# A change to a kernel

A Trainium2 kernel in raw Bass. Each change is traced through the code before it is run; then its result is given, and at the end why.

## The inputs

From the reference program:

~~~python
kernel_name = 'mk_gps_d1_gnn_r8_0c7856'
~~~

The reference program's inputs, by name, type and shape:

~~~text
x: float32 [1250, 1024]
src: int32 [40000]
dst: int32 [40000]
L0_gnn_W: float32 [1024, 1024]
L0_gnn_b: float32 [1024]
L0_mix_w_qkv: float32 [1024, 3072]
L0_mix_b_qkv: float32 [3072]
L0_mix_w_proj: float32 [1024, 1024]
L0_mix_b_proj: float32 [1024]
L0_ffn_w_gate: float32 [384, 1024]
L0_ffn_w_up: float32 [384, 1024]
L0_ffn_w_down: float32 [1024, 384]
~~~

## The kernel

This version passes the check below. Parts that the changes do not touch are left out, as marked.

~~~python
from contextlib import ExitStack
import concourse.bass as bass
from concourse import mybir
F32 = mybir.dt.float32
F32R = mybir.dt.float32r
F16 = mybir.dt.float16
BF16 = mybir.dt.bfloat16
I32 = mybir.dt.int32
ALU = mybir.AluOpType
ACT = mybir.ActivationFunctionType
AX = mybir.AxisListType
ds = bass.ds
# ... lines 13 to 16 left out
def gps_layer(nc, x, src, dst, w_gnn, b_gnn, w_qkv, b_qkv, w_proj, b_proj, w_gate, w_up, w_down, out):
    N, D = x.shape
    P = 125
    T = N // P
    KD = D // 128
    E = src.shape[0]
    Q = 4
    G = E // (P * Q)
    HC = 512
    NH, HD = 16, 64
    HK = HC // 2
    NPAIR = NH // 2
    I = w_up.shape[0]
    KI = I // 128
    CW = 418
    CS = (N - CW) // 2
    NC = 3
# ... lines 34 to 48 left out
    def pack(at, end, *tensors):
        made = []
        for name, shape, dt in tensors:
            made.append(place(name, shape, dt, at))
            at += size(shape, dt)
        assert at <= end, (tensors[0][0], at - end)
        return made
    RX = region(T * D * 4)
    R1 = region(T * D * 4)
    R2 = region(T * D * 4)
    RA = region(size([P, T, N], F32))
    RW = region(2 * KD * HC * 4)
    end = top[0]
# ... lines 62 to 73 stand in the diff
    (xTh, xTl, RK, L) = pack(R2, RW,
        ("xTh", [128, KD, N], F32R), ("xTl", [128, KD, N], F32R),
        ("RK", [128, 2, 2, HC], F32),
        ("L", [128, NPAIR // 2, 128], F32))
    (WAh, WAl) = pack(RW, end, ("WAh", [128, KD, HC], F32R), ("WAl", [128, KD, HC], F32R))
# ... lines 79 to 89 stand in the diff
        ("tmp", [P, 4, HK], F32))
    (Q0h, Q0l) = pack(RX, R1, ("Q0h", [128, NPAIR // 2, N], F32R), ("Q0l", [128, NPAIR // 2, N], F32R))
    (Q1h, Q1l) = pack(R1, R2, ("Q1h", [128, NPAIR // 2, N], F32R), ("Q1l", [128, NPAIR // 2, N], F32R))
    QS = [(Q0h, Q0l), (Q1h, Q1l)]
    (Q0u, Q0v) = pack(RX, R1, ("Q0u", [128, NPAIR // 2, N], F32), ("Q0v", [128, NPAIR // 2, N], F32))
    (Q1u, Q1v) = pack(R1, R2, ("Q1u", [128, NPAIR // 2, N], F32), ("Q1v", [128, NPAIR // 2, N], F32))
    QF = [(Q0u, Q0v), (Q1u, Q1v)]
    (MBh, MBl, xs, bp) = pack(R2, RA, ("MBh", [128, NPAIR, HC], F32R), ("MBl", [128, NPAIR, HC], F32R),
        ("xs", [P, 3, HC], F32), ("bp", [P, HC], F32))
    MS = [(place("MAh", [128, NPAIR, HC], F32R, RW), place("MAl", [128, NPAIR, HC], F32R, RW + KD * HC * 4)), (MBh, MBl)]
    Ar = place("Ar", [P, T, N], F32R, RA)
    X1 = place("X1", [P, T, D], F32, R2)
    HS = [pack(r, r + T * D * 4, (f"hs{n}h", [P, T, HC], F32R), (f"hs{n}l", [P, T, HC], F32R)) for n, r in enumerate((RX, R1))]
    hr = place("hr", [P, 8, HC], F32, RW)
    x2 = place("x2", [P, T, D], F32, RX)
# ... lines 105 to 111 left out
    ident = place("ident", [128, 128], F32)
    KVB = place("KVB", [128, NPAIR, 128], F32)
    mask = place("mask", [128, 128], F32)
    ones = place("ones", [128, 2], F32)
    b8 = place("b8", [KD, 128], F32, R2 + 16384)
    bq = place("bq", [128, KD], F32)
# ... lines 118 to 122 left out
    bnd = place("bnd", [1, 3 * T + 2], I32)
# ... lines 124 to 128 left out
    A_d = nc.dram_tensor("A_d", [N, N], F32, kind="Internal").ap()
    h_d = nc.dram_tensor("h_d", [N, D], F32, kind="Internal").ap()
    y_d = nc.dram_tensor("y_d", [N, D], F32, kind="Internal").ap()
    W_d = nc.dram_tensor("W_d", [3, 2, 128, 3 * D], F32, kind="Internal").ap()
    s1 = small[0:P, 0:T]; negm = small[0:P, T:2 * T]; s2 = small[0:P, 2 * T:3 * T]
    rstd = small[0:P, 3 * T:4 * T]; nmr = small[0:P, 4 * T:5 * T]
    deg = small[0:P, 5 * T:6 * T]; dis = small[0:P, 6 * T:7 * T]
    mhalf = small[0:P, 7 * T:8 * T]
    var2 = small[0:P, 8 * T:9 * T]; rstd2 = small[0:P, 9 * T:10 * T]
    nmr2 = small[0:P, 10 * T:11 * T]; m2 = small[0:P, 11 * T:12 * T]
    amax = small[:, 120:140]
    gmax = small[:, 140:150]
    sc = small[:, 150:170]
# ... lines 142 to 149 stand in the diff
        bank = [ctx.enter_context(nc.psum_tensor(f"bank{i}", [128, 512], F32)) for i in range(8)]
        def sem(name):
            return ctx.enter_context(nc.semaphore(name))
        s_consts = sem("consts")
        s_ld_e = sem("ld_e")
        s_ld_x = sem("ld_x")
        s_ld_bq = sem("ld_bq")
        s_ef = sem("ef")
        s_cmm_ready = sem("cmm_ready")
        s_e_tr = sem("e_tr")
        s_eT_ready = sem("eT_ready")
        s_rng_mm = sem("rng_mm")
# ... lines 162 to 168 stand in the diff
        s_self_loops = sem("self_loops")
        s_d_acc = sem("d_acc")
        s_a_st = sem("a_st")
        s_deg_mm = sem("deg_mm")
        s_deg_cp = sem("deg_cp")
        s_dmax = sem("dmax")
        s_dmax_all = sem("dmax_all")
        s_flag = sem("flag")
# ... lines 177 to 181 left out
        s_xn_ready = sem("xn_ready")
        s_tr_mm = sem("tr_mm")
        s_tr_hi = sem("tr_hi")
        s_tr_lo = sem("tr_lo")
# ... lines 186 to 191 left out
        s_f_st = sem("f_st")
# ... lines 193 to 202 left out
        s_sp_lo = sem("sp_lo")
        s_ld_bk = sem("ld_bk")
        s_kv_free = sem("kv_free")
        s_kv_mm = sem("kv_mm")
        s_kv_raw = sem("kv_raw")
        s_kv_er = sem("kv_er")
        s_kv_ready = sem("kv_ready")
        s_kvt_mm = sem("kvt_mm")
        s_kvt_a = sem("kvt_a")
        s_kvt_d = sem("kvt_d")
        s_q_mm = sem("q_mm")
        s_q_e = sem("q_e")
        s_q_r = sem("q_r")
# ... lines 216 to 223 left out
        s_m_mm = sem("m_mm")
# ... lines 225 to 237 left out
        s_ld_x1 = sem("ld_x1")
# ... lines 239 to 280 left out
        s_ld_k = [s_ld_k0, s_ld_k1]
# ... lines 282 to 285 left out
        def cols(h):
            return slice(HC * h, HC * (h + 1))
        def f32(t):
            return t.bitcast(F32)
        @block.sync
        def _(sp):
            wk = w_qkv.rearrange("(k p) n -> p k n", p=128)
            wp = w_proj.rearrange("(k p) n -> p k n", p=128)
            for i, e in enumerate((dst, src)):
# ... lines 295 to 300 stand in the diff
            for n in range(GJ + FJ):
                f = n - GJ
                if f < 0:
                    to, rows = wr[:, n % 2, :], w_gnn[128 * n:128 * (n + 1), :]
                elif f < 3:
                    to, rows = fr[:, f % 2, :], down[:, D * f:D * (f + 1)]
# ... lines 307 to 332 stand in the diff
            sp.wait_ge(s_q_mm, NQ)
            sp.dma_start(bp[:], b_proj[cols(0)].partition_broadcast(P)).then_inc(s_ld_bp, 16)
            for i in range(3):
                sp.dma_start(xs[:, i, :], xt[i][:, cols(0)]).then_inc(s_xs[i], 16)
            sp.wait_ge(s_m_mm, 2 * NPAIR)
            sp.dma_start(Ar[:].bitcast(F32), A_d.rearrange("(t p) n -> p t n", p=P)).then_inc(s_ld_a, 16)
            def gnn_features(n):
                if n >= 8:
                    sp.wait_ge(s_hs_lo, n - 7)
                sp.dma_start(hr[:, n % 8, :], ht[n % T][:, cols(n // T)]).then_inc(s_hr[n % 8], 16)
            for i in range(3, 2 * T):
                if i == T:
                    sp.wait_ge(s_p_ev, T)
                    sp.dma_start(bp[:], b_proj[cols(1)].partition_broadcast(P)).then_inc(s_ld_bp, 16)
                if i == T + 4:
                    sp.wait_ge(s_p_mm, T)
                    for n in range(4):
                        sp.wait_ge(s_hst[n], 16 * 5)
                    for n in range(8):
                        gnn_features(n)
                sp.wait_ge(s_ys[i % 3], 16 * (i // 3))
                sp.dma_start(xs[:, i % 3, :], xt[i % T][:, cols(i // T)]).then_inc(s_xs[i % 3], 16)
# ... lines 355 to 363 stand in the diff
            sp.wait_ge(s_xq_mm, 3 * KD)
            for part, t in enumerate((Wgh, Wgl)):
                sp.dma_start(f32(t[:].rearrange("p k n -> p (k n)")), W_d[1, part]).then_inc(s_ld_wg, 16)
            sp.wait_ge(s_u_mm, 2 * KI * NC)
            for part, t in enumerate((Wdh, Wdl)):
                sp.dma_start(f32(t[:].rearrange("p k n -> p (k n)")), W_d[0, part]).then_inc(s_ld_wd, 16)
            ot = out.rearrange("(t p) d -> t p d", p=P)
            for t in range(T):
                sp.wait_ge(s_dn_ev, 2 * (t + 1))
                sp.dma_start(ot[t], X1[:, t, :]).then_inc(s_stored, 16)
            sp.wait_ge(s_stored, 16 * T)
        @block.gpsimd
        def _(pool):
# ... lines 377 to 393 left out
            const(pool.affine_select(out=ident[:], in_=ident[:], compare_op=ALU.not_equal, fill=1.0, base=0, pattern=[[-1, 128]], channel_multiplier=1))
# ... lines 395 to 400 left out
            pool.wait_ge(s_consts, CONSTS)
            pool.wait_ge(s_sum2, T)
            pool.tensor_scalar(s2, s2, 1.0 / D, 1e-5, ALU.mult, ALU.add).then_inc(s_pchain, 1)
            pool.wait_ge(s_pchain, 1)
            pool.tensor_tensor(rstd, s2, mhalf, ALU.pow).then_inc(s_pchain, 1)
# ... lines 406 to 422 stand in the diff
            pool.partition_all_reduce(gmax[:, 8:9], gmax[:, 9:10], 128, bass.bass_isa.ReduceOp.max).then_inc(s_dmax_all, 1)
            ht = h_d.rearrange("(t p) d -> t p d", p=P)
            for i in range(2 * T):
                pool.wait_ge(s_h_b, i + 1)
                pool.dma_start(ht[i % T][:, cols(i // T)], hst[:, i % 4, :]).then_inc(s_hst[i % 4], 16)
                n = AFTER.get(i, 0)
                if n >= GJ:
                    f = n - GJ
                    pool.wait_ge(s_wt_hi, 2 * (n + 1))
                    pool.wait_ge(s_wt_lo, 2 * (n + 1))
                    for part, t in enumerate((FSh, FSl)):
                        if f < 3:
                            to = W_d[0, part][:, D * f:D * (f + 1)].rearrange("p (k n) -> p k n", n=128)
                        else:
                            w, a = divmod(f - 3, KI)
                            to = W_d[1 + w, part].rearrange("p (k n) -> p k n", n=I)[:, :, 128 * a:128 * (a + 1)]
                        pool.dma_start(to, f32(t[:])).then_inc(s_f_st, 16)
            def lows(i):
                half, c, m = i // (4 * NC), i // 4 % NC, i % 4
# ... lines 442 to 445 left out
            for i in range(NQ):
                half, c, m = i // (4 * NC), i // 4 % NC, i % 4
# ... lines 448 to 467 left out
        def _(act):
            act.wait_ge(s_ld_x, 16)
            act.wait_ge(s_consts, CONSTS)
            for t in range(T):
                act.activation(xn[:, t, :], X[:, t, :], ACT.Copy, accum_out=s1[:, t:t + 1]).then_inc(s_sum1, 1)
            act.wait_ge(s_sum1, T)
            act.activation(negm, s1, ACT.Copy, scale=-1.0 / D).then_inc(s_mean1, 1)
            act.wait_ge(s_mean1, 1)
            for t in range(T):
                act.activation(xn[:, t, :], X[:, t, :], ACT.Square, bias=negm[:, t:t + 1], accum_out=s2[:, t:t + 1]).then_inc(s_sum2, 1)
            act.wait_ge(s_rstd_ready, 1)
            for t in range(T):
                act.activation(xn[:, t, :], X[:, t, :], ACT.Identity, scale=rstd[:, t:t + 1], bias=nmr[:, t:t + 1]).then_inc(s_xn_ready, 1)
            for t in range(T):
                act.wait_ge(s_a_mm, t + 1)
# ... lines 483 to 495 stand in the diff
                    b = 4 * (u % 2)
                    ps = bank[4 + u % 4][:, :].rearrange("p (k n) -> p k n", n=128)
                    act.wait_ge(s_wt_mm, u + 1)
                    if n < GJ:
                        h, a = divmod(n, 4)
                        act.activation(WS[1 - h][0][:, b:b + 4, 128 * a:128 * (a + 1)], ps, ACT.Copy).then_inc(s_wt_hi, 1)
                    else:
                        if u % 2 == 0 and n > GJ:
                            act.wait_ge(s_f_st, 32 * (n - GJ))
                        act.activation(FSh[:, b:b + 4, :], ps, ACT.Copy).then_inc(s_wt_hi, 1)
            def split_high(n, to, waits):
                act.wait_ge(s_ld_k[n % 2], waits)
                act.activation(WS[to][0][:, 2 * (n % 4):2 * (n % 4) + 2, :], RK[:, n % 2, :, :], ACT.Copy).then_inc(s_sp_hi, 1)
# ... lines 509 to 517 left out
            with act.Fori(0, 2) as jj:
                for par in range(2):
                    j = jj * 2 + par
                    for t in range(T):
# ... lines 522 to 525 left out
                        if t % 2 == 1 and t < 8:
                            kp = t // 2
# ... lines 528 to 538 left out
            def finish_query(i):
                half, c, m = i // (4 * NC), i // 4 % NC, i % 4
# ... lines 541 to 544 left out
            def query_high(i):
                half, c, m = i // (4 * NC), i // 4 % NC, i % 4
# ... lines 547 to 550 left out
            for i in range(NQ):
                half, c, m = i // (4 * NC), i // 4 % NC, i % 4
# ... lines 553 to 590 left out
            for g in range(2):
                for i in range(KI):
                    for c in range(NC):
                        o = (CW - CS) * (c > 0)
                        act.wait_ge(s_u_mm, n + 1)
                        act.activation((up, gate)[g][:, i, CS * c + o:CS * c + CW], bank[n % 4][:, o:CW], ACT.Copy, scale=sc[:, 0:1]).then_inc(s_u_ev, 1)
# ... lines 597 to 600 left out
            for k in range(KI):
                act.activation(oh[:, k, :], gate[:, k, :], ACT.Copy, bias=-MAGIC).then_inc(s_o_hi, 1)
        @block.vector
        def _(dve):
            dve.wait_ge(s_ld_e, 16 * 2)
            dve.wait_ge(s_consts, CONSTS)
            for i in range(2):
                dve.tensor_copy(Ef[:, i, :], Ei[:, i, :]).then_inc(s_ef, 1)
            dve.wait_ge(s_ef, 2)
            dve.tensor_reduce(cmm[:, 0:1], Ef[:, 0, :], AX.X, ALU.min).then_inc(s_cmm_ready, 1)
            dve.tensor_reduce(cmm[:, 1:2], Ef[:, 0, :], AX.X, ALU.max).then_inc(s_cmm_ready, 1)
# ... lines 612 to 617 stand in the diff
            dve.scalar_tensor_tensor(out=ov[:], in0=bank[1][0:T, 0:G], scalar=tb[:, 0:1], in1=ovt[:], op0=ALU.is_ge, op1=ALU.mult).then_inc(s_rng_ready, 1)
            dve.wait_ge(s_rng_ready, 2)
            dve.tensor_tensor(rev[:], ov[:], rev[:], ALU.mult).then_inc(s_rng_ready, 1)
            dve.tensor_tensor(gp1[:], ov[:], gp1[:], ALU.mult).then_inc(s_rng_ready, 1)
            dve.wait_ge(s_rng_ready, 4)
            dve.tensor_reduce(tl[:, 0:1], rev[:], AX.X, ALU.max).then_inc(s_rng_ready, 1)
            dve.tensor_reduce(tl[:, 1:2], gp1[:], AX.X, ALU.max).then_inc(s_rng_ready, 1)
            dve.wait_ge(s_rng_ready, 6)
            dve.tensor_scalar(tl[:, 2:3], tl[:, 0:1], -1.0, float(G), ALU.mult, ALU.add).then_inc(s_rng_ready, 1)
            dve.wait_ge(s_rng_ready, 7)
            dve.tensor_scalar(tl[:, 3:4], tl[:, 2:3], float(G - 2), None, ALU.min).then_inc(s_rng_ready, 1)
            dve.wait_ge(s_rng_ready, 8)
            dve.tensor_scalar(tl[:, 4:5], tl[:, 3:4], 2.0, None, ALU.add).then_inc(s_rng_ready, 1)
# ... lines 631 to 637 left out
            dve.tensor_tensor(ov[0:1, 0:T], ovt[0:1, 0:T], ovt[0:1, T:2 * T], ALU.subtract).then_inc(s_rng_ready, 1)
            dve.tensor_copy(bnd[0:1, T:3 * T], ovt[0:1, T:3 * T]).then_inc(s_bnd_ready, 1)
            dve.wait_ge(s_rng_ready, 13)
            dve.tensor_scalar(bnd[0:1, 0:T], ov[0:1, 0:T], float(G), None, ALU.add).then_inc(s_bnd_ready, 1)
            dve.wait_ge(s_bnd_ready, 2)
            dve.sem_inc(s_oh_free, Q)
            dve.sem_inc(s_a_ev, 2)
            dve.sem_inc(s_kvt_a, 4)
            dve.sem_inc(s_kvt_d, 2)
            dve.wait_ge(s_eT_ready, 2)
            with dve.Fori(0, T) as t:
                first = dve.value_load(bnd[0:1, ds(t, 1)], min_val=0, max_val=2 * G)
                begin = dve.value_load(bnd[0:1, ds(t + T, 1)], min_val=0, max_val=G * T)
                last = dve.value_load(bnd[0:1, ds(t + 2 * T, 1)], min_val=2, max_val=G * T)
                with dve.Fori(begin, last) as step:
# ... lines 653 to 675 stand in the diff
                i.then_inc(s_fq, 1)
                dve.wait_ge(s_fq, cq[0])
            def quantise_weight(n):
                w = fr[:, n % 2, :]
                w3 = w.rearrange("p (b e) -> p b e", e=BLK)
                dve.wait_ge(s_ld_j[n % 2], 16 * (n // 2 + 1))
                link(dve.tensor_reduce(wmx[:, 0, :], w3, AX.X, ALU.max, apply_absolute_value=True))
                link(dve.tensor_scalar(wmx[:, 0, :], wmx[:, 0, :], 1.0 / WMAX, FLOOR, ALU.mult, ALU.max))
                link(dve.reciprocal(wmx[:, 1, :], wmx[:, 0, :]))
                link(dve.tensor_tensor(w3, w3, wmx[:, 1, :].unsqueeze(2).to_broadcast([128, NB, BLK]), ALU.mult))
                link(dve.tensor_scalar(w, w, MAGIC, MAGIC, ALU.add, ALU.subtract))
                link(dve.tensor_scalar(w, w, WMAX, -WMAX - 1.0, ALU.min, ALU.max))
                link(dve.tensor_tensor(w3, w3, wmx[:, 0, :].unsqueeze(2).to_broadcast([128, NB, BLK]), ALU.mult))
            def low(n):
                for u in (2 * n, 2 * n + 1):
# ... lines 691 to 693 left out
                    if n < GJ:
                        h, a = divmod(n, 4)
                        at = (slice(0, 128), slice(b, b + 4), slice(128 * a, 128 * (a + 1)))
                        dve.tensor_tensor(WS[1 - h][1][at], ps, f32(WS[1 - h][0][at]), ALU.subtract).then_inc(s_wt_lo, 1)
                    else:
                        if u % 2 == 0 and n > GJ:
                            dve.wait_ge(s_f_st, 32 * (n - GJ))
                        dve.tensor_tensor(FSl[:, b:b + 4, :], ps, f32(FSh[:, b:b + 4, :]), ALU.subtract).then_inc(s_wt_lo, 1)
            def split_low(n, to):
                at = (slice(0, 128), slice(2 * (n % 4), 2 * (n % 4) + 2), slice(0, HC))
                dve.wait_ge(s_sp_hi, n + 1)
                dve.tensor_tensor(WS[to][1][at], RK[:, n % 2, :, :], f32(WS[to][0][at]), ALU.subtract).then_inc(s_sp_lo, 1)
            dve.wait_ge(s_ld_bg, 16)
            for n in range(4):
                low(n)
            for i in range(2 * T):
                h = i // T
                dve.wait_ge(s_h_mm, i + 1)
# ... lines 712 to 717 stand in the diff
                    if GJ <= n + 1 < GJ + FJ:
                        quantise_weight(n + 1)
                if i in SPLIT0:
                    split_low(SPLIT0[i], 1)
            dve.wait_ge(s_ld_bk, 16)
            dve.wait_ge(s_h_b, 2 * T)
            dve.sem_inc(s_kv_free, 5)
            dve.sem_inc(s_kv_ready, 2)
            with dve.Fori(0, 2) as jj:
                for par in range(2):
                    j = jj * 2 + par
                    for t in range(T + 1):
                        if t < T:
                            dve.wait_ge(s_kv_mm, j * T + t + 1)
                            dve.tensor_tensor(KV[:, t, 0:HK], bank[t % 5][0:P, 0:HK], bkv[:, ds(j * HK, HK)], ALU.add)
                            dve.tensor_tensor(KV[:, t, HK:HC], bank[t % 5][0:P, HK:HC], bkv[:, ds(j * HK + D, HK)], ALU.add).then_inc(s_kv_raw, 1)
# ... lines 734 to 738 left out
                        if t % 2 == 1 and t < 8:
                            kp = t // 2
# ... lines 741 to 748 left out
            def invert(i):
                half, c, m = i // (4 * NC), i // 4 % NC, i % 4
# ... lines 751 to 756 left out
            for i in range(NQ):
                half, c, m = i // (4 * NC), i // 4 % NC, i % 4
# ... lines 759 to 773 left out
            for i in range(2 * NPAIR):
                h, p = divmod(i, NPAIR)
                dve.wait_ge(s_m_hi, i + 1)
                dve.tensor_tensor(MS[h][1][:, p, :], bank[i % 4][:, :], f32(MS[h][0][:, p, :]), ALU.subtract).then_inc(s_m_lo, 1)
            for i in range(2 * T):
# ... lines 779 to 781 left out
                dve.tensor_tensor(xs[:, i % 3, :], bank[4 + i % 4][0:P, :], xs[:, i % 3, :], ALU.add).then_inc(s_p_x, 1)
# ... lines 783 to 785 left out
                dve.tensor_tensor(xs[:, i % 3, :], xs[:, i % 3, :], bp[:], ALU.add).then_inc(s_p_ev, 1)
            def features_low(n):
                h, t = divmod(n, T)
                dve.wait_ge(s_hs_hi, n + 1)
                dve.scalar_tensor_tensor(out=HS[h][1][:, t, :], in0=hr[:, n % 8, :], scalar=dis[:, t:t + 1], in1=f32(HS[h][0][:, t, :]), op0=ALU.mult, op1=ALU.subtract).then_inc(s_hs_lo, 1)
# ... lines 791 to 799 stand in the diff
                dve.scalar_tensor_tensor(out=X1[:, t, cols(h)], in0=bank[i % 4][0:P, :], scalar=dis[:, t:t + 1], in1=X1[:, t, cols(h)], op0=ALU.mult, op1=ALU.add).then_inc(s_g_ev, 1)
                if h == 1:
                    dve.wait_ge(s_g_ev, T + t + 1)
                    if t >= 1:
                        dve.wait_ge(s_bn2, 2 * t)
                    for q in range(2):
                        dve.bn_stats(bst[:, q, :], X1[:, t, cols(q)]).then_inc(s_st2, 1)
# ... lines 807 to 810 left out
                    dve.tensor_scalar(var2[:, t:t + 1], bag[:, 1:2], 1e-5, None, ALU.add).then_inc(s_bn2, 1)
                    if t >= 1:
                        dve.wait_ge(s_x2_ready, t)
                        dve.tensor_reduce(amax[0:P, t - 1:t], x2[:, t - 1, :], AX.X, ALU.max, apply_absolute_value=True).then_inc(s_x2_max, 1)
# ... lines 815 to 873 left out
            dve.sem_inc(s_o_q, 1)
            for k in range(KI):
                dve.wait_ge(s_o_hi, k + 1)
                dve.scalar_tensor_tensor(out=ol[:, k, :], in0=gate[:, k, :], scalar=MAGIC, in1=f32(oh[:, k, :]), op0=ALU.subtract, op1=ALU.subtract).then_inc(s_o_lo, 1)
            for t in range(T):
                for h in range(2):
                    n = 2 * t + h
                    at = X1[:, t, :].rearrange("r (p a) -> r a p", a=KD)[:, 4 * h:4 * h + 4, :]
                    dve.wait_ge(s_dn_mm, n + 1)
                    dve.scalar_tensor_tensor(out=at, in0=bank[n % 4][0:P, :].rearrange("r (a p) -> r a p", a=4), scalar=sc[0:P, 8:9], in1=at, op0=ALU.mult, op1=ALU.add).then_inc(s_dn_ev, 1)
        @block.tensor
        def _(pe):
            pe.wait_ge(s_consts, CONSTS)
            pe.wait_ge(s_ef, 2)
# ... lines 888 to 894 stand in the diff
            m.then_inc(s_rng_mm, 1)
            pe.wait_ge(s_rng_ready, 11)
            pe.matmul(bank[2][0:1, 0:T], tl[:, 3:4], ident[0:T, 0:T], start=True, stop=True)
            pe.matmul(bank[2][0:1, T:2 * T], tl[:, 6:7], U[:], start=True, stop=True)
            pe.matmul(bank[2][0:1, 2 * T:3 * T], tl[:, 6:7], U[:], start=True, stop=False)
            pe.matmul(bank[2][0:1, 2 * T:3 * T], tl[:, 6:7], ident[0:T, 0:T], start=False, stop=True).then_inc(s_row_mm, 1)
            pe.wait_ge(s_bnd_ready, 2)
            with pe.Fori(0, T // 2) as tt:
                for par in range(2):
                    t = tt * 2 + par
                    begin = pe.value_load(bnd[0:1, ds(t + T, 1)], min_val=0, max_val=G * T)
                    last = pe.value_load(bnd[0:1, ds(t + 2 * T, 1)], min_val=2, max_val=G * T)
                    pe.wait_ge(s_a_ev, t + 1)
                    for b, (a, w) in enumerate(AW):
# ... lines 909 to 927 stand in the diff
                for k in range(count):
                    for left, right in terms:
# ... lines 930 to 947 stand in the diff
                    rows = wr[:, n % 2, :]
                else:
                    pe.wait_ge(s_fq, 7 * (n - GJ + 1))
                    rows = fr[:, n % 2, :]
                for u in (2 * n, 2 * n + 1):
                    if u >= 4:
                        pe.wait_ge(s_wt_lo, u - 3)
                    for q in range(4):
                        b = 4 * (u % 2) + q
                        m = pe.transpose(bank[4 + u % 4][:, 128 * q:128 * (q + 1)], rows[:, 128 * b:128 * (b + 1)], ident[:])
# ... lines 958 to 964 stand in the diff
                    pe.wait_ge(s_wt_lo, 8 * (h + 1))
                if i >= 4:
                    pe.wait_ge(s_h_b, i - 3)
                Wh, Wl = WS[1 - h]
                product(bank[i % 4][0:P, :], (
                    (lambda k: xTh[:, k, P * t:P * (t + 1)], lambda k: Wh[:, k, :]),
                    (lambda k: xTh[:, k, P * t:P * (t + 1)], lambda k: Wl[:, k, :]),
                    (lambda k: xTl[:, k, P * t:P * (t + 1)], lambda k: Wh[:, k, :])), KD).then_inc(s_h_mm, 1)
# ... lines 973 to 998 stand in the diff
            def denominators(i):
                half, c, m = i // (4 * NC), i // 4 % NC, i % 4
                o = (CW - CS) * (c > 0)
                pe.wait_ge(s_l_ready, 4 * (half + 1))
                pe.wait_ge(s_q_ready, i + 1)
# ... lines 1004 to 1022 stand in the diff
                h, p = divmod(i, NPAIR)
                n = 24 + i // 2
                if i % 2 == 0:
                    pe.wait_ge(s_ld_k[n % 2], 32 * (n // 2 + 1))
                if i >= 4:
                    pe.wait_ge(s_m_lo, i - 3)
                pe.matmul(bank[i % 4][:, :], KVB[:, p, :], RK[:, n % 2, p % 2, :], start=True, stop=True).then_inc(s_m_mm, 1)
            pe.wait_ge(s_q_lo, NQ)
            pe.wait_ge(s_m_lo, 2 * NPAIR)
            for i in range(2 * T):
                h, t = divmod(i, T)
# ... lines 1034 to 1071 left out
            for g in range(2):
                Wh, Wl = ((Wuh, Wul), (Wgh, Wgl))[g]
# ... lines 1074 to 1087 left out
            Wh, Wl = [w[:].rearrange("p k n -> p (k n)").rearrange("p (a b n) -> p a b n", b=KI, n=128) for w in (Wdh, Wdl)]
# ... lines 1089 to 1114 left out
~~~

## The check

Each version is built for the chip and then run in the instruction-level simulator with its race detector on. The run must end, and the outputs must be finite and agree with the reference within bounds. A version can fail by a data race, a semaphore race, a deadlock, NaN or inf, wrong values, a read of memory that it has not written, or a refusal by the build. The simulator fills memory that was never written with NaN and refuses most reads of bytes that still belong to an earlier tile.

## Change 1, to the kernel above

~~~diff
--- before.py
+++ after.py
@@ -62,12 +62,12 @@
     Q1 = R2 + 2 * KD * N * 4
     X = place("X", [P, T, D], F32, RX)
     xn = place("xn", [P, T, D], F32, R1)
-    (Dacc, Ei, Ef) = pack(R2, RA,
-        ("Dacc", [P, N], F32),
+    (Ei, Ef) = pack(R2, RA,
         ("Ei", [G, 2, Q * P], I32), ("Ef", [G, 2, Q * P], F32))
     Ac = place("Ac", [P, T, N], F32, RA)
-    (S1H, D1H, iota16, eT, gp1, rev, ov, ovt, zrow, zerob) = pack(RW, end,
+    (S1H, D1H, dif, iota16, eT, gp1, rev, ov, ovt, zrow, zerob) = pack(RW, end,
         ("S1H", [P, Q, N], BF16), ("D1H", [P, Q, 128], BF16),
+        ("dif", [P, Q, P], F16),
         ("iota16", [P, N], F16), ("eT", [P, G, 2, Q], F32),
         ("gp1", [T, G], F32), ("rev", [T, G], F32), ("ov", [T, G], F32), ("ovt", [T, G], F32),
         ("zrow", [P, 418], BF16), ("zerob", [P, 128], BF16))
@@ -79,11 +79,12 @@
     (WBh, WBl, hst) = pack(R1, R2, ("WBh", [128, KD, HC], F32R), ("WBl", [128, KD, HC], F32R),
         ("hst", [P, 4, HC], F32))
     WS = [(WAh, WAl), (WBh, WBl)]
-    (wr, bg, fr, FSh, FSl) = pack(RX, R1,
+    (wr, bg, fr, FSh, FSl, Dacc) = pack(RX, R1,
         ("wr", [128, 2, D], F32),
         ("bg", [P, D], F32),
         ("fr", [128, 2, D], F32),
-        ("FSh", [128, KD, 128], F32R), ("FSl", [128, KD, 128], F32R))
+        ("FSh", [128, KD, 128], F32R), ("FSl", [128, KD, 128], F32R),
+        ("Dacc", [P, N], F32))
     (KV, bkv, tmp) = pack(RX, R1,
         ("KV", [P, T, HC], F32),
         ("bkv", [P, 2 * D], F32),
@@ -142,8 +143,8 @@
     CONSTS = 18
     GJ = 8
     FJ = 9
-    AFTER = {i: 4 + i for i in range(GJ + FJ - 4)}
-    SPLIT0 = {GJ + FJ - 4 + i: i for i in range(4)}
+    AFTER = dict(zip((0, 2, 3, 5, 6, 8, 9, 11, 12, 13, 15, 16, 17), range(4, GJ + FJ)))
+    SPLIT0 = {10: 0, 14: 1, 18: 2, 19: 3}
     NQ = 2 * NC * 4
     ctx = ExitStack()
     with ctx:
@@ -162,7 +163,10 @@
         s_rng_ready = sem("rng_ready")
         s_row_mm = sem("row_mm")
         s_bnd_ready = sem("bnd_ready")
-        s_oh_ready = sem("oh_ready")
+        s_src_ready = sem("src_ready")
+        s_dst_ready = sem("dst_ready")
+        s_dif_ready = sem("dif_ready")
+        s_go = sem("go")
         s_oh_free = sem("oh_free")
         s_a_mm = sem("a_mm")
         s_a_ev = sem("a_ev")
@@ -295,6 +299,19 @@
                 sp.dma_start(Ei[:, i, :], e.rearrange("(g p) -> g p", p=Q * P)).then_inc(s_ld_e, 16)
             sp.dma_start(b8[:], b_qkv[0:D].rearrange("(k p) -> k p", p=128)).then_inc(s_ld_bq, 16)
             sp.dma_start(X[:], x.rearrange("(t p) d -> p t d", p=P)).then_inc(s_ld_x, 16)
+            def piece(n):
+                c, kp = divmod(n, 4)
+                if n >= 2 and n - 2 < 24:
+                    sp.wait_ge(s_sp_lo, n - 1)
+                elif n >= 2:
+                    sp.wait_ge(s_m_mm, 2 * (n - 2 - 24 + 1))
+                for half in range(2):
+                    if c < 4:
+                        w = wk[:, 2 * kp:2 * kp + 2, D * (1 + half) + HK * c:D * (1 + half) + HK * (c + 1)]
+                    else:
+                        c0 = HC * (c % 2) + HK * half
+                        w = (wk if c < 6 else wp)[:, 2 * kp:2 * kp + 2, c0:c0 + HK]
+                    sp.dma_start(RK[:, n % 2, :, HK * half:HK * (half + 1)], w).then_inc(s_ld_k[n % 2], 16)
             sp.wait_ge(s_xn_ready, T)
             sp.dma_start(bg[:], b_gnn.partition_broadcast(P)).then_inc(s_ld_bg, 16)
             down = w_down.rearrange("(p a) i -> p (a i)", p=128)
@@ -307,26 +324,23 @@
                 else:
                     w, a = divmod(f - 3, KI)
                     to, rows = fr[:, f % 2, :], (w_gate, w_up)[w][128 * a:128 * (a + 1), :]
+                if n == 2:
+                    for t in range(T):
+                        sp.wait_ge(s_self_loops, t + 1)
+                        sp.dma_start(A_d[P * t:P * (t + 1), :], Ac[:, t, :]).then_inc(s_a_st, 16)
                 if n >= 2:
                     sp.wait_ge(s_wt_mm, 2 * (n - 1))
                 sp.dma_start(to, rows).then_inc(s_ld_j[n % 2], 16)
-            sp.wait_ge(s_a_st, 16 * T)
-            for n in range(32):
-                c, kp = divmod(n, 4)
-                if n >= 2 and n - 2 < 24:
-                    sp.wait_ge(s_sp_lo, n - 1)
-                elif n >= 2:
-                    sp.wait_ge(s_m_mm, 2 * (n - 2 - 24 + 1))
-                for half in range(2):
-                    if c < 4:
-                        w = wk[:, 2 * kp:2 * kp + 2, D * (1 + half) + HK * c:D * (1 + half) + HK * (c + 1)]
-                    else:
-                        c0 = HC * (c % 2) + HK * half
-                        w = (wk if c < 6 else wp)[:, 2 * kp:2 * kp + 2, c0:c0 + HK]
-                    sp.dma_start(RK[:, n % 2, :, HK * half:HK * (half + 1)], w).then_inc(s_ld_k[n % 2], 16)
-                if n == 3:
-                    sp.wait_ge(s_f_st, 32 * FJ)
-                    sp.dma_start(bkv[:], b_qkv[D:3 * D].partition_broadcast(P)).then_inc(s_ld_bk, 16)
+                if n == 8:
+                    sp.wait_ge(s_a_st, 16 * T)
+                    piece(0)
+                    piece(1)
+                if n in (13, 16):
+                    piece(2 + n // 16)
+            sp.wait_ge(s_f_st, 32 * FJ)
+            sp.dma_start(bkv[:], b_qkv[D:3 * D].partition_broadcast(P)).then_inc(s_ld_bk, 16)
+            for n in range(4, 32):
+                piece(n)
             xt = x.rearrange("(t p) d -> t p d", p=P)
             yt = y_d.rearrange("(t p) d -> t p d", p=P)
             ht = h_d.rearrange("(t p) d -> t p d", p=P)
@@ -355,9 +369,13 @@
             for n in range(3):
                 sp.wait_ge(s_ys[n], 16 * ((2 * T + 2 - n) // 3))
             sp.wait_ge(s_p_mm, 2 * T)
-            sp.dma_start(X1[:], y_d.rearrange("(t p) d -> p t d", p=P)).then_inc(s_ld_x1, 16)
-            for n in range(8, 2 * T):
+            yp = y_d.rearrange("(t p) d -> p t d", p=P)
+            gnn_features(8)
+            gnn_features(9)
+            sp.dma_start(X1[:, :, cols(0)], yp[:, :, cols(0)]).then_inc(s_ld_x1, 16)
+            for n in range(10, 2 * T):
                 gnn_features(n)
+            sp.dma_start(X1[:, :, cols(1)], yp[:, :, cols(1)]).then_inc(s_ld_x1, 16)
             sp.wait_ge(s_hs_lo, 2 * T)
             for part, t in enumerate((Wuh, Wul)):
                 sp.dma_start(f32(t[:].rearrange("p k n -> p (k n)")), W_d[2, part]).then_inc(s_ld_wu, 16)
@@ -406,17 +424,36 @@
             pool.wait_ge(s_pchain, 2)
             pool.wait_ge(s_mean1, 1)
             pool.tensor_tensor(nmr, negm, rstd, ALU.mult).then_inc(s_rstd_ready, 1)
-            for t in range(T):
+            pool.wait_ge(s_xn_ready, T)
+            pool.memset(Dacc[:], 0.0).then_inc(s_d_acc, 1)
+            pool.wait_ge(s_bnd_ready, 2)
+            pool.wait_ge(s_eT_ready, 2)
+            pool.sem_inc(s_dst_ready, Q)
+            def targets(t):
+                first = pool.value_load(bnd[0:1, ds(t, 1)], min_val=0, max_val=2 * G)
+                begin = pool.value_load(bnd[0:1, ds(t + T, 1)], min_val=0, max_val=G * T)
+                last = pool.value_load(bnd[0:1, ds(t + 2 * T, 1)], min_val=2, max_val=G * T)
+                with pool.Fori(begin, last) as step:
+                    g = pool.snap(nc.s_assert_within(step + first - G, 0, G - 1, skip_runtime_bounds_check_because='the steps of a tile take groups from its first to its last'))
+                    pool.wait_ge(s_dst_ready, step * Q + Q)
+                    pool.tensor_tensor(dif[:], iota16[:, ds(t * P, P)].unsqueeze(1).to_broadcast([P, Q, P]), eT[:, ds(g, 1), 0, :].rearrange("p a q -> p (a q)").unsqueeze(2).to_broadcast([P, Q, P]), ALU.subtract).then_inc(s_dif_ready, 1)
+                    pool.wait_ge(s_dif_ready, step + 1)
+                    for q in range(Q):
+                        pool.wait_ge(s_oh_free, step * Q + q + 1)
+                        pool.sem_inc(s_go, 1)
+                        pool.tensor_scalar(D1H[:, q, 0:P], dif[:, q, :], 0.0, None, ALU.is_equal).then_inc(s_dst_ready, 1)
+            def accumulate(t):
                 pool.wait_ge(s_a_ev, t + 3)
-                own = Ac[:, t, P * t:P * (t + 1)]
+                own = Ac[:, ds(t, 1), ds(P * t, P)].rearrange("p a n -> p (a n)")
                 pool.tensor_tensor(own, own, ident[0:P, 0:P], ALU.add).then_inc(s_self_loops, 1)
                 pool.wait_ge(s_self_loops, t + 1)
-                pool.dma_start(A_d[P * t:P * (t + 1), :], Ac[:, t, :]).then_inc(s_a_st, 16)
-                if t == 0:
-                    pool.tensor_copy(Dacc[:], Ac[:, 0, :]).then_inc(s_d_acc, 1)
-                else:
-                    pool.wait_ge(s_d_acc, t)
-                    pool.tensor_tensor(Dacc[:], Dacc[:], Ac[:, t, :], ALU.add).then_inc(s_d_acc, 1)
+                pool.wait_ge(s_d_acc, t + 1)
+                pool.tensor_tensor(Dacc[:], Dacc[:], Ac[:, ds(t, 1), :].rearrange("p a n -> p (a n)"), ALU.add).then_inc(s_d_acc, 1)
+            targets(0)
+            with pool.Fori(1, T) as t:
+                targets(t)
+                accumulate(t - 1)
+            accumulate(T - 1)
             pool.wait_ge(s_deg_cp, 2)
             pool.tensor_tensor(dis, deg, mhalf, ALU.pow).then_inc(s_dis_ready, 1)
             pool.wait_ge(s_dmax, 1)
@@ -483,13 +520,12 @@
                 for b, (a, w) in enumerate(AW):
                     i = act.activation(Ac[:, t, a:a + w], bank[3 * (t % 2) + b][0:P, 0:w], ACT.Copy)
                 i.then_inc(s_a_ev, 1)
-            act.wait_ge(s_deg_mm, 1)
             n = 0
             for k in range(KD):
                 for a in range(0, T, 4):
                     w = P * min(4, T - a)
                     act.wait_ge(s_tr_mm, n + 1)
-                    act.activation(xTh[:, k, P * a:P * a + w], bank[n % 4][:, 0:w], ACT.Copy).then_inc(s_tr_hi, 1)
+                    act.activation(xTh[:, k, P * a:P * a + w], bank[(6 + n) % 8][:, 0:w], ACT.Copy).then_inc(s_tr_hi, 1)
                     n += 1
             def high(n):
                 for u in (2 * n, 2 * n + 1):
@@ -612,6 +648,7 @@
             dve.wait_ge(s_e_tr, 1)
             for i in range(2):
                 dve.tensor_copy(eT[:, :, i, :], bank[6 + i][0:P, 0:Q * G].rearrange("p (q g) -> p g q", q=Q)).then_inc(s_eT_ready, 1)
+            dve.tensor_copy(bq[:], bank[7][:, Q * G:Q * G + KD]).then_inc(s_deg_cp, 1)
             dve.wait_ge(s_rng_mm, 1)
             dve.tensor_scalar(ovt[:], bank[0][0:T, 0:G], tb[:, 1:2], None, ALU.is_le).then_inc(s_rng_ready, 1)
             dve.wait_ge(s_rng_ready, 1)
@@ -653,23 +690,19 @@
                     g = dve.snap(nc.s_assert_within(step + first - G, 0, G - 1, skip_runtime_bounds_check_because='the steps of a tile take groups from its first to its last'))
                     for q in range(Q):
                         dve.wait_ge(s_oh_free, step * Q + q + 1)
-                        dve.tensor_scalar(D1H[:, q, 0:P], iota16[:, ds(t * P, P)], eT[:, ds(g, 1), 0, q], None, ALU.is_equal)
-                        dve.tensor_scalar(S1H[:, q, :], iota16[:], eT[:, ds(g, 1), 1, q], None, ALU.is_equal).then_inc(s_oh_ready, 1)
-            dve.wait_ge(s_deg_mm, 1)
-            dve.tensor_copy(deg, bank[6][0:P, 0:T]).then_inc(s_deg_cp, 1)
-            dve.tensor_copy(bq[:], bank[7][:, 0:KD]).then_inc(s_deg_cp, 1)
-            dve.wait_ge(s_deg_cp, 2)
-            dve.tensor_reduce(gmax[0:P, 9:10], deg, AX.X, ALU.max).then_inc(s_dmax, 1)
+                        dve.tensor_scalar(S1H[:, q, :], iota16[:], eT[:, ds(g, 1), 1, q], None, ALU.is_equal).then_inc(s_src_ready, 1)
             dve.wait_ge(s_a_st, 16 * T)
             n = 0
             for k in range(KD):
                 for a in range(0, T, 4):
                     w = P * min(4, T - a)
                     dve.wait_ge(s_tr_hi, n + 1)
-                    dve.tensor_tensor(xTl[:, k, P * a:P * a + w], bank[n % 4][:, 0:w], f32(xTh[:, k, P * a:P * a + w]), ALU.subtract).then_inc(s_tr_lo, 1)
+                    dve.tensor_tensor(xTl[:, k, P * a:P * a + w], bank[(6 + n) % 8][:, 0:w], f32(xTh[:, k, P * a:P * a + w]), ALU.subtract).then_inc(s_tr_lo, 1)
                     n += 1
-            dve.wait_ge(s_dmax_all, 1)
-            dve.tensor_copy(bnd[0:1, 3 * T:3 * T + 1], gmax[0:1, 8:9]).then_inc(s_flag, 1)
+            dve.wait_ge(s_deg_mm, 1)
+            dve.tensor_copy(deg, bank[0][0:P, 0:T]).then_inc(s_deg_cp, 1)
+            dve.wait_ge(s_deg_cp, 2)
+            dve.tensor_reduce(gmax[0:P, 9:10], deg, AX.X, ALU.max).then_inc(s_dmax, 1)
             cq = [0]
             def link(i):
                 cq[0] += 1
@@ -712,6 +745,9 @@
                 if i >= 4:
                     dve.wait_ge(s_hst[i % 4], 16 * (i // 4))
                 dve.tensor_tensor(hst[:, i % 4, :], bank[i % 4][0:P, :], bg[:, cols(h)], ALU.add).then_inc(s_h_b, 1)
+                if i == 0:
+                    dve.wait_ge(s_dmax_all, 1)
+                    dve.tensor_copy(bnd[0:1, 3 * T:3 * T + 1], gmax[0:1, 8:9]).then_inc(s_flag, 1)
                 if i in AFTER:
                     n = AFTER[i]
                     low(n)
@@ -791,9 +827,10 @@
             dve.wait_ge(s_dis_ready, 1)
             for n in range(T):
                 features_low(n)
-            dve.wait_ge(s_ld_x1, 16)
             for i in range(2 * T):
                 h, t = divmod(i, T)
+                if t == 0:
+                    dve.wait_ge(s_ld_x1, 16 * (h + 1))
                 if h == 0:
                     features_low(T + t)
                 dve.wait_ge(s_g_mm, i + 1)
@@ -888,7 +925,8 @@
             for i in range(2):
                 for q in range(Q):
                     m = pe.transpose(bank[6 + i][0:P, G * q:G * (q + 1)], Ef[:, i, P * q:P * (q + 1)], ident[0:G, 0:G])
-            m.then_inc(s_e_tr, 1)
+            pe.wait_ge(s_ld_bq, 16)
+            pe.transpose(bank[7][:, Q * G:Q * G + KD], b8[:], ident[0:KD, 0:KD]).then_inc(s_e_tr, 1)
             pe.wait_ge(s_cmm_ready, 2)
             for i in range(2):
                 m = pe.matmul(bank[i][0:T, 0:G], cmm[:, i:i + 1].to_broadcast([G, T]), ident[0:G, 0:G], start=True, stop=True)
@@ -909,19 +947,14 @@
                         pe.matmul(bank[3 * par + b][0:P, 0:w], zerob[:, 0:P], zrow[:, 0:w], start=True, stop=False, skip_group_check=True)
                     with pe.Fori(begin, last) as step:
                         for q in range(Q):
-                            pe.wait_ge(s_oh_ready, step * Q + q + 1)
+                            pe.wait_ge(s_dst_ready, step * Q + q + Q + 1)
+                            pe.wait_ge(s_src_ready, step * Q + q + 1)
                             for b, (a, w) in enumerate(AW):
                                 m = pe.matmul(bank[3 * par + b][0:P, 0:w], D1H[:, q, 0:P], S1H[:, q, a:a + w], start=False, stop=False, skip_group_check=True)
                             m.then_inc(s_oh_free, 1)
                     for b, (a, w) in enumerate(AW):
                         m = pe.matmul(bank[3 * par + b][0:P, 0:2], zerob[:, 0:P], zrow[:, 0:2], start=False, stop=True, skip_group_check=True)
                     m.then_inc(s_a_mm, 1)
-            pe.wait_ge(s_d_acc, T)
-            pe.wait_ge(s_ld_bq, 16)
-            for t in range(T):
-                m = pe.matmul(bank[6][0:P, t:t + 1], Dacc[:, P * t:P * (t + 1)], ones[0:P, 0:1], start=True, stop=True)
-            m = pe.transpose(bank[7][:, 0:KD], b8[:], ident[0:KD, 0:KD])
-            m.then_inc(s_deg_mm, 1)
             def product(to, terms, count):
                 last = len(terms) * count - 1
                 n = 0
@@ -930,18 +963,23 @@
                         m = pe.matmul(to, left(k), right(k), start=(n == 0), stop=(n == last))
                         n += 1
                 return m
-            pe.wait_ge(s_a_ev, T + 2)
             pe.wait_ge(s_xn_ready, T)
             n = 0
             for k in range(KD):
                 for a in range(0, T, 4):
-                    if n >= 4:
-                        pe.wait_ge(s_tr_lo, n - 3)
+                    if n in (2, 5):
+                        pe.wait_ge(s_a_ev, T + 1 + n // 5)
+                    if n >= 8:
+                        pe.wait_ge(s_tr_lo, n - 7)
                     for t in range(a, min(a + 4, T)):
-                        m = pe.transpose(bank[n % 4][:, P * (t - a):P * (t - a + 1)], xn[:, t, 128 * k:128 * (k + 1)], ident[0:P, 0:P])
+                        m = pe.transpose(bank[(6 + n) % 8][:, P * (t - a):P * (t - a + 1)], xn[:, t, 128 * k:128 * (k + 1)], ident[0:P, 0:P])
                     m.then_inc(s_tr_mm, 1)
                     n += 1
-            pe.wait_ge(s_deg_cp, 2)
+            pe.wait_ge(s_tr_lo, n)
+            pe.wait_ge(s_d_acc, T + 1)
+            for t in range(T):
+                m = pe.matmul(bank[0][0:P, t:t + 1], Dacc[:, P * t:P * (t + 1)], ones[0:P, 0:1], start=True, stop=True)
+            m.then_inc(s_deg_mm, 1)
             def transposed_weights(n):
                 if n < GJ:
                     pe.wait_ge(s_ld_j[n % 2], 16 * (n // 2 + 1))
@@ -958,7 +996,7 @@
                     m.then_inc(s_wt_mm, 1)
             for n in range(4):
                 transposed_weights(n)
-            pe.wait_ge(s_tr_lo, 3 * KD)
+            pe.wait_ge(s_deg_cp, 2)
             for i in range(2 * T):
                 h, t = divmod(i, T)
                 if t == 0:
@@ -973,26 +1011,46 @@
                 if i in AFTER:
                     transposed_weights(AFTER[i])
             pe.wait_ge(s_wt_lo, 2 * (GJ + FJ))
-            with pe.Fori(0, 2) as jj:
-                for par in range(2):
-                    j = jj * 2 + par
-                    Wh, Wl = WS[1 - par]
+            def kv_tiles(j, tiles):
+                Wh, Wl = WS[1 - j % 2]
+                for t in tiles:
                     pe.wait_ge(s_sp_lo, j * 4 + 4)
+                    pe.wait_ge(s_kv_free, j * T + t + 1)
+                    product(bank[t % 5][0:P, :], (
+                        (lambda k: xTh[:, k, P * t:P * (t + 1)], lambda k: Wh[:, k, :]),
+                        (lambda k: xTh[:, k, P * t:P * (t + 1)], lambda k: Wl[:, k, :]),
+                        (lambda k: xTl[:, k, P * t:P * (t + 1)], lambda k: Wh[:, k, :])), KD).then_inc(s_kv_mm, 1)
+            def kv_products(j):
+                pe.wait_ge(s_kv_ready, (j + 1) * T + 2)
+                pe.wait_ge(s_kvt_a, j * 4 + 4)
+                pe.wait_ge(s_kvt_d, j * 2 + 2)
+                for pr in range(2):
                     for t in range(T):
-                        pe.wait_ge(s_kv_free, j * T + t + 1)
-                        product(bank[t % 5][0:P, :], (
-                            (lambda k: xTh[:, k, P * t:P * (t + 1)], lambda k: Wh[:, k, :]),
-                            (lambda k: xTh[:, k, P * t:P * (t + 1)], lambda k: Wl[:, k, :]),
-                            (lambda k: xTl[:, k, P * t:P * (t + 1)], lambda k: Wh[:, k, :])), KD).then_inc(s_kv_mm, 1)
-                    pe.wait_ge(s_kv_ready, (j + 1) * T + 2)
-                    pe.wait_ge(s_kvt_a, j * 4 + 4)
-                    pe.wait_ge(s_kvt_d, j * 2 + 2)
-                    for pr in range(2):
-                        for t in range(T):
-                            pe.matmul(bank[5 + pr][:, 0:128], KV[:, t, HK + 128 * pr:HK + 128 * (pr + 1)], KV[:, t, 128 * pr:128 * (pr + 1)], start=(t == 0), stop=(t == T - 1))
-                        for t in range(T):
-                            m = pe.matmul(bank[5 + pr][:, 128:129], KV[:, t, 128 * pr:128 * (pr + 1)], ones[0:P, 0:1], start=(t == 0), stop=(t == T - 1))
-                    m.then_inc(s_kvt_mm, 1)
+                        pe.matmul(bank[5 + pr][:, 0:128], KV[:, t, HK + 128 * pr:HK + 128 * (pr + 1)], KV[:, t, 128 * pr:128 * (pr + 1)], start=(t == 0), stop=(t == T - 1))
+                    for t in range(T):
+                        m = pe.matmul(bank[5 + pr][:, 128:129], KV[:, t, 128 * pr:128 * (pr + 1)], ones[0:P, 0:1], start=(t == 0), stop=(t == T - 1))
+                m.then_inc(s_kvt_mm, 1)
+            def query_tile(i):
+                half, c, m = i // (4 * NC), i // 4 % NC, i % 4
+                Wh, Wl = WS[1 - half]
+                if i % (4 * NC) == 0:
+                    pe.wait_ge(s_sp_lo, 20 + 4 * half)
+                if i >= 4:
+                    pe.wait_ge(s_q_r, i - 3)
+                product(bank[m][:, 0:CW], (
+                    (lambda k: Wh[:, k, 128 * m:128 * (m + 1)], lambda k: xTh[:, k, CS * c:CS * c + CW]),
+                    (lambda k: Wh[:, k, 128 * m:128 * (m + 1)], lambda k: xTl[:, k, CS * c:CS * c + CW]),
+                    (lambda k: Wl[:, k, 128 * m:128 * (m + 1)], lambda k: xTh[:, k, CS * c:CS * c + CW])), KD).then_inc(s_q_mm, 1)
+            kv_tiles(0, range(2))
+            for j in range(4):
+                kv_tiles(j, range(2, T))
+                if j < 3:
+                    kv_tiles(j + 1, range(2))
+                else:
+                    pe.wait_ge(s_kv_free, 4 * T + 2)
+                    query_tile(0)
+                    query_tile(1)
+                kv_products(j)
             pe.wait_ge(s_kvt_d, 10)
             pe.wait_ge(s_kvt_a, 20)
             pe.wait_ge(s_kv_free, 4 * T + 5)
@@ -1004,19 +1062,10 @@
                 if i >= 2:
                     pe.wait_ge(s_q_dp, i - 1)
                 pe.matmul(bank[4 + i % 2][:, o:CW], L[:, m, :], QF[half][0][:, m, CS * c + o:CS * c + CW], start=True, stop=True).then_inc(s_q_den, 1)
-            for i in range(NQ):
-                half, c, m = i // (4 * NC), i // 4 % NC, i % 4
-                Wh, Wl = WS[1 - half]
-                if i % (4 * NC) == 0:
-                    pe.wait_ge(s_sp_lo, 20 + 4 * half)
-                if i >= 4:
-                    pe.wait_ge(s_q_r, i - 3)
-                product(bank[m][:, 0:CW], (
-                    (lambda k: Wh[:, k, 128 * m:128 * (m + 1)], lambda k: xTh[:, k, CS * c:CS * c + CW]),
-                    (lambda k: Wh[:, k, 128 * m:128 * (m + 1)], lambda k: xTl[:, k, CS * c:CS * c + CW]),
-                    (lambda k: Wl[:, k, 128 * m:128 * (m + 1)], lambda k: xTh[:, k, CS * c:CS * c + CW])), KD).then_inc(s_q_mm, 1)
-                if i >= 1:
-                    denominators(i - 1)
+            for i in range(1, NQ):
+                if i >= 2:
+                    query_tile(i)
+                denominators(i - 1)
             denominators(NQ - 1)
             pe.wait_ge(s_q_r, NQ)
             for i in range(2 * NPAIR):
~~~

### Trace

1. The hunks, in order.
- Layout: `Dacc` leaves R2 for RX after `FSl`; `dif` joins RW.
- `AFTER`/`SPLIT0` get new keys.
- Semaphores: `s_oh_ready` goes; `s_src_ready`, `s_dst_ready`, `s_dif_ready`, `s_go` come.
- sync: `piece(n)` is factored out; the `A_d` stores move here from gpsimd; `X1` loads in two halves.
- gpsimd: builds `D1H` through `dif`, memsets `Dacc`, accumulates in a `Fori`.
- scalar: drops its `s_deg_mm` wait; xT banks become `(6 + n) % 8`.
- vector: `bq` copied early, only `S1H` built, degree after the `xTl` loop, flag at i=0, `s_ld_x1` waited twice.
- tensor: `b8` transpose early, degree matmul in bank 0, KV unrolled with two tiles ahead, two query tiles before the last `kv_products`.

2. Sizes. `NC = 3` and `CW = 418` with P=125 suggest N=1250, T=10; D=1024 gives KD=8 (`GJ = 8`, four per 512 columns). RX: wr 8192 + bg 4096 + fr 8192 + FSh 4096 + FSl 4096 + Dacc 5000 = 33672, limit 40960. RW grows by 1000 bytes for `dif`, and the larger S1H is only 10000 of 32768. `Ei`, `Ef` end at 8000, below `b8` at 16384. Space closes.

3. `Dacc` lies over X. The memset follows `pool.wait_ge(s_xn_ready, T)`, after X's last reader. Later `tmp` (28672..32768) lies over it, but the degree matmul precedes all KV matmuls on the tensor queue. `s_d_acc`: memset makes 1, `accumulate(t)` waits t+1 and makes t+2, final 11; tensor waits `T + 1`. Closed.

4. One-hot handshake. `s_dst_ready` starts at 4. Step 0: gpsimd waits 4, writes `dif`, waits `s_dif_ready` 1, then for q waits `s_oh_free` q+1 (the vector engine's `sem_inc` gives 4). The tensor engine waits `step * Q + q + Q + 1` = 5..8 and `s_src_ready` 1..4. Step 1: gpsimd waits 8, so every reader of `dif` is done; `s_oh_free` 5 means slot 0 of step 0 was consumed. A middle step 20 waits 84, then 81..84 on free; the same pattern holds. Steps continue across tiles as `begin`/`last` do. `eT` and `bnd` are waited on by gpsimd. `dif` in F16: differences stay below 1250 in size, exact integers. GpSimd operands are all SBUF. `s_go` is never waited on in printed lines.

5. Can gpsimd block the tiles? `targets(t)` precedes `accumulate(t - 1)`, and tile t needs only `s_a_ev` t+1, evacuation of tile t-2 by scalar. No cycle.

6. Does `xTl` overwrite `Ac` while gpsimd still adds it? The vector engine waits `s_a_st` 160. `xTl` spans R2+40000..80000, that is RA-960..39040, tiles 0 to 7 of `Ac` (5000 bytes each). 160 needs `s_self_loops` 10, issued after `accumulate(8)` passed `s_d_acc` 9, which is the completed add of tile 7. So the bytes touched are free. `RK` spans RA 39040..47232, tiles 7 to 9; `piece(0)` is after `s_wt_mm` 14, and every weight transpose follows `pe.wait_ge(s_d_acc, T + 1)`. Closed by both waits.

7. xT banks. n=0,1 take banks 6,7, formerly eT and `bq` sources. Gpsimd waits `s_eT_ready` before supplying `s_dst_ready`. The `bq` copy precedes the vector ops that raise `s_bnd_ready` and `s_src_ready`, both waited on by tensor; the Trainium skill's VectorE page has the next op starting only after the pipe empties, and the PSUM page gives a strict FIFO. n=2 uses bank 0 after `s_a_ev` 11 (tile 8 evacuated, banks 0-2); n=5 uses bank 3 after 12 (tile 9). n=8 returns to bank 6 after `s_tr_lo` 1; n=23 waits 16. The degree matmul waits 24, so bank 0 is free; product 0 waits `s_deg_cp` 2, which includes the degree copy. Scalar's removed wait guarded R2: `Ef`, `Ei` and `b8` are read before `s_tr_mm` can rise.

8. `b8` transpose: tensor waits `s_ld_bq`; output columns Q·G..Q·G+8 of bank 7. G is `E // (P * Q)` = 80, so Q·G+8 is 328, within the 512 columns. `s_e_tr` moves to this later transpose, and tensor completes in order. `s_deg_cp` reaches 2 with the degree copy, as its waiters need.

9. New schedule. Pairs run 0→4, 2→5, 3→6, 5→7, 6→8, 8→9, 9→10, 11→11, 12→12, 13→13, 15→14, 16→15, 17→16. Half 1 needs `s_wt_lo` 16: weight 7 at i=5. `piece(2)` after load 13 waits `s_sp_lo` 1, raised at i=10; load 13 needs transposes of weight 11 at i=11. Load 14 is needed by `quantise_weight(14)` at i=13 and waits weight 12 at i=12. `piece(3)` waits 2 (i=14); split 2 is at i=18, split 3 at 19. No cycle on sync.

10. Split 0 at i=10 writes `WB`, read by products 0..9. If scalar follows the same i order, it has already done `high(10)`, waiting `s_wt_mm` 22, whose transpose is issued after product 9; TensorE matmuls finish in program order. Scalar's loop (509 to 517) is left out; `SPLIT0` is keyed by i, so that order is what the printed lines suggest.

11. `X1` halves. The second DMA follows `gnn_features(19)`, which waits `s_hs_lo` 12; vector reaches 11 and 12 only after passing `s_ld_x1` 16. So the two DMAs cannot fill each other's count, and there is no deadlock: 11 and 12 need the first half, loaded `hr` and, for 12, `s_g_mm` 1, not the second half. Columns 1 are first touched at i=10, after 32. Closed.

12. KV look-ahead. Tiles (j+1, 0..1) now signal `s_kv_mm` before `kv_products(j)` reads `KV`. Does vector overwrite `KV[:, 0, :]` early? It waits only `s_kv_mm` there. However `s_kvt_d` must gain two per j, and vector's part producing it (within 741 to 748) must follow `s_kvt_mm`; if it sits at the end of j in that in-order queue, tile (j+1, 0) comes after the products. Those lines are left out. `sp_lo` 8 for j=1 arrives with the splits at t=1,3,5,7, before tensor needs them; `s_kv_free` 11 means tile 5 has left bank 0. For j=3, 42 means tiles 0..36, freeing banks 0 and 1 (t=5, 6).

13. Early query tiles write only banks 0 and 1, while products use 5 and 6. `Q0` overlays `KV`, but scalar and vector finish their KV loops first, with `s_kvt_a` and `s_kvt_d` raised four and two per j. `query_tile(2)` and `denominators(0)` come after `s_kv_free` 45, 10 and 20. The order query 0, 1, den 0, query 2 is the old one.

14. Weighing. No printed line yields a fault. The riskiest new access is vector's `xTl` write over `Ac`, closed by `pool.wait_ge(s_d_acc, t + 1)` together with the self-loop chain. Remaining doubt lies in the unprinted kvt and split lines and in gpsimd's dynamic access patterns. The forecast is a pass.

Verdict before the run: it passes the check (chance of passing: 79 in 100).

### Result

The version passed the check.

## Why change 1 passed

A near version deadlocked:

~~~text
DeadlockException: Deadlock detected!
simulate(): machine quiescent with 7 timeline(s) still parked — deadlock:
  Core 0: SP waits for PE, PE waits for DVE, DVE waits for ACT, ACT waits for SP.
  The program has branches, so an instruction said to be still to come may never run.
  Core 0: SP is stuck at I-190 (DMACopy, kernel.py:320): wt_mm (Sem139) is 24 and must be >= 26. PE I-3979 (Matmult, kernel.py:989) would add 1, but comes 4 instructions after I-3975, where PE is stuck; 9 more instructions would add to it.
[cut]
~~~

From that version to this one:

~~~diff
--- before.py
+++ after.py
@@ -300,4 +300,17 @@
             sp.dma_start(b8[:], b_qkv[0:D].rearrange("(k p) -> k p", p=128)).then_inc(s_ld_bq, 16)
             sp.dma_start(X[:], x.rearrange("(t p) d -> p t d", p=P)).then_inc(s_ld_x, 16)
+            def piece(n):
+                c, kp = divmod(n, 4)
+                if n >= 2 and n - 2 < 24:
+                    sp.wait_ge(s_sp_lo, n - 1)
+                elif n >= 2:
+                    sp.wait_ge(s_m_mm, 2 * (n - 2 - 24 + 1))
+                for half in range(2):
+                    if c < 4:
+                        w = wk[:, 2 * kp:2 * kp + 2, D * (1 + half) + HK * c:D * (1 + half) + HK * (c + 1)]
+                    else:
+                        c0 = HC * (c % 2) + HK * half
+                        w = (wk if c < 6 else wp)[:, 2 * kp:2 * kp + 2, c0:c0 + HK]
+                    sp.dma_start(RK[:, n % 2, :, HK * half:HK * (half + 1)], w).then_inc(s_ld_k[n % 2], 16)
             sp.wait_ge(s_xn_ready, T)
             sp.dma_start(bg[:], b_gnn.partition_broadcast(P)).then_inc(s_ld_bg, 16)
@@ -319,21 +332,14 @@
                     sp.wait_ge(s_wt_mm, 2 * (n - 1))
                 sp.dma_start(to, rows).then_inc(s_ld_j[n % 2], 16)
-            sp.wait_ge(s_a_st, 16 * T)
-            for n in range(32):
-                c, kp = divmod(n, 4)
-                if n >= 2 and n - 2 < 24:
-                    sp.wait_ge(s_sp_lo, n - 1)
-                elif n >= 2:
-                    sp.wait_ge(s_m_mm, 2 * (n - 2 - 24 + 1))
-                for half in range(2):
-                    if c < 4:
-                        w = wk[:, 2 * kp:2 * kp + 2, D * (1 + half) + HK * c:D * (1 + half) + HK * (c + 1)]
-                    else:
-                        c0 = HC * (c % 2) + HK * half
-                        w = (wk if c < 6 else wp)[:, 2 * kp:2 * kp + 2, c0:c0 + HK]
-                    sp.dma_start(RK[:, n % 2, :, HK * half:HK * (half + 1)], w).then_inc(s_ld_k[n % 2], 16)
-                if n == 3:
-                    sp.wait_ge(s_f_st, 32 * FJ)
-                    sp.dma_start(bkv[:], b_qkv[D:3 * D].partition_broadcast(P)).then_inc(s_ld_bk, 16)
+                if n == 8:
+                    sp.wait_ge(s_a_st, 16 * T)
+                    piece(0)
+                    piece(1)
+                if n in (13, 16):
+                    piece(2 + n // 16)
+            sp.wait_ge(s_f_st, 32 * FJ)
+            sp.dma_start(bkv[:], b_qkv[D:3 * D].partition_broadcast(P)).then_inc(s_ld_bk, 16)
+            for n in range(4, 32):
+                piece(n)
             xt = x.rearrange("(t p) d -> t p d", p=P)
             yt = y_d.rearrange("(t p) d -> t p d", p=P)
~~~

The tightest place is the sync queue. Split 0 now runs at i=10 (`SPLIT0 = {10: 0, ...}`), while weights 11 to 16 are still to come in `AFTER`. `split_high` waits on `s_ld_k`, so `piece(0)` must be queued before the first load whose awaited transposes need DVE work that comes after split 0, which is load 14. `if n == 8:` ensures this. Load 8 waits `s_wt_mm` 14 (weight 6, i=3), and pieces 0 and 1 then wait only for `s_a_st`.

The near version queued every RK load after all 17 weight loads. Its SP stuck at 26 = 2·(14-1), load 14, with the count at 24 (weights 0 to 11). The rest of the ring is likely this. PE waits in `transposed_weights(12)` for `s_fq` 35, which `quantise_weight(12)` gives at i=11. DVE is held at i=10 in `split_low` on `s_sp_hi`. ACT waits for `s_ld_k[0]`, and that DMA stands behind SP's blocked load.

Before change 1 the same order was safe, because splits began at i=13, after the last `AFTER` entry at 12.

Deciding rule, from code and message: a queue stopped at a wait issues nothing behind it. The run settles this for the simulator only.

On a chip. No chip run of this version is shown, and a pass in the simulator leaves that open.

The trace in hindsight. The forecast was right. Step 9 came nearest to the point, recounting the sync waits of loads 13 and 14 and of pieces 2 and 3. It never set `piece(0)` against split 0 at i=10, the near version's failure; only step 6 places that piece, "after `s_wt_mm` 14".

Step 7 is false in "the next op starting only after the pipe empties": the Trainium skill's VectorE page adds that an op which is not held starts earlier, and that the drain is no visibility fence. The `bq` copy's order before bank 7 is reused thus rests on less than claimed.

Steps 10 and 12 rested on left-out lines. The pass settles those doubts, and the dynamic access patterns, for the simulator.

To carry over. When a consumer of a DMA is moved earlier in a loop, check that the DMA is queued ahead of any wait on its issuing engine which that consumer's own progress must satisfy.
